# A change to a kernel

A Trainium2 kernel in Tile. Each change is traced through the code before it is run; then its result is given, and at the end why.

## The inputs

From the reference program:

~~~python
kernel_name = 'mk_prb_d1_jaxref_r4_5d60d1'
~~~

The reference program's inputs, by name, type and shape:

~~~text
L0_attn_x: float32 [2, 4096, 512]
L0_attn_W_to_kv: float32 [128, 512]
L0_attn_W_compress: float32 [64, 128]
L0_attn_ln_gamma: float32 [64]
L0_attn_ln_beta: float32 [64]
L0_attn_W_q_comp: float32 [64, 64]
L0_attn_W_kv_comp: float32 [128, 64]
L0_attn_W_comp2lat: float32 [128, 64]
L0_attn_W_out_res: float32 [512, 128]
L0_attn_b_out_res: float32 [512]
L0_ffn_router_w: float32 [16, 512]
L0_ffn_gate_w: float32 [16, 512, 256]
L0_ffn_up_w: float32 [16, 512, 256]
L0_ffn_down_w: float32 [16, 256, 512]
L0_ffn_shared_gate_w: float32 [512, 512]
L0_ffn_shared_up_w: float32 [512, 512]
L0_ffn_shared_down_w: float32 [512, 512]
~~~

## The kernel

This version passes the check below.

~~~python
from contextlib import ExitStack
import concourse.bass as bass
import concourse.tile as tile
from concourse import mybir
from concourse.masks import make_identity
from concourse._compat import with_exitstack
F32 = mybir.dt.float32
I32 = mybir.dt.int32
U32 = mybir.dt.uint32
AF = mybir.ActivationFunctionType
ALU = mybir.AluOpType
AX = mybir.AxisListType
DRAM = bass.MemoryType.DRAM
PSUM = bass.MemoryType.PSUM
SP = mybir.EngineType.SP
ORDERED = {mybir.EngineType.PE, mybir.EngineType.DVE, mybir.EngineType.Activation}
P = 128
NB, T, D = 2, 4096, 512
NTOK = NB * T
NT = NTOK // P
NG = NTOK // 512
GPB = T // 512
NPR = T // 256
NPA = 7
DC = 64
NE, FE, FS = 16, 256, 512
TOPK = 2
EPS = 1e-5
NEG = -1e30
SCALE = 1.0 / 8.0
SB = 256
NPF = -(-(NTOK * TOPK - NE * (SB - 1)) // SB)
NBLK = (NTOK * TOPK + NE * (P - 1)) // P
NSG = NBLK - 2 * NPF
NU = NPF + NSG
NSLOT = NBLK * P
NTAIL = 6
WBUFS = 3
GBUFS = 6
@with_exitstack
def tile_mla_then_moe(
    ctx: ExitStack,
    tc: tile.TileContext,
    x: bass.AP,
    W_to_kv: bass.AP,
    W_compress: bass.AP,
    ln_gamma: bass.AP,
    ln_beta: bass.AP,
    W_q_comp: bass.AP,
    W_kv_comp: bass.AP,
    W_comp2lat: bass.AP,
    W_out_res: bass.AP,
    b_out_res: bass.AP,
    router_w: bass.AP,
    gate_w: bass.AP,
    up_w: bass.AP,
    down_w: bass.AP,
    shared_gate_w: bass.AP,
    shared_up_w: bass.AP,
    shared_down_w: bass.AP,
    rope: bass.AP,
    out: bass.AP,
):
    nc = tc.nc
    mm, tr = nc.tensor.matmul, nc.tensor.transpose
    V, S, G = nc.vector, nc.scalar, nc.gpsimd
    dram = ctx.enter_context(tc.tile_pool(name="dram", bufs=1, space=DRAM))
    xn_d = dram.tile([NTOK, D + TOPK], F32, name="xn_d")
    acc_d = dram.tile([NTOK, D], F32, name="acc_d")
    y_d = dram.tile([NSLOT, D], F32, name="y_d")
    order_d = [dram.tile([NE * NTOK, 1], F32, name=f"order_d{t}") for t in range(4)]
    ps = ctx.enter_context(tc.tile_pool(name="ps", bufs=2, space=PSUM))
    def psA(name):
        return ps.tile([P, 2, 512], F32, tag="A", name=name)
    def psB(name):
        return ps.tile([P, 512], F32, tag="B", name=name)
    def psO(name, second=False):
        return ps.tile([P, 512], F32, tag="T" if second else "O", name=name, bufs=1)
    keep = ctx.enter_context(tc.tile_pool(name="keep", bufs=1))
    def kept(shape, dtype, name):
        return keep.tile(shape, dtype, tag=name, name=name)
    ident = kept([P, P], F32, "ident")
    make_identity(nc, ident)
    eps_t = kept([P, 1], F32, "eps_t")
    G.memset(eps_t, EPS)
    mask = kept([P, 512], F32, "mask")
    G.memset(mask, 0.0)
    G.affine_select(out=mask[:, 384:512], in_=mask[:, 384:512], compare_op=ALU.is_ge, fill=NEG,
                    base=0, pattern=[[-1, P]], channel_multiplier=1)
    qT = [kept([P, 512], F32, f"qT{h}") for h in range(GPB)]
    kT = [kept([P, 512], F32, f"kT{h}") for h in range(GPB)]
    vv = [kept([P, NB, 4, DC], F32, f"vv{h}") for h in range(GPB)]
    WO = kept([P, D], F32, "WO")
    rl = kept([P, NB, 2 * NPR], F32, "rl")
    pos_all = kept([P, TOPK, NT], U32, "pos_all")
    pos = [pos_all[:, k] for k in range(TOPK)]
    table = kept([P, NBLK], U32, "table")
    choice = kept([P, NBLK], F32, "choice")
    eb = kept([1, NU], I32, "eb")
    used = kept([1, 1], I32, "used")
    iot = kept([P, NBLK], F32, "iot")
    G.iota(iot, pattern=[[1, NBLK]], base=0, channel_multiplier=0, allow_small_or_imprecise_dtypes=True)
    at = ctx.enter_context(tc.tile_pool(name="at", bufs=2))
    tb = ctx.enter_context(tc.tile_pool(name="rt", bufs=1))
    ones = tb.tile([P, P], F32, name="ones")
    G.memset(ones, 1.0)
    tri = tb.tile([P, P], F32, name="tri")
    G.memset(tri, 1.0)
    G.affine_select(out=tri, in_=tri, compare_op=ALU.is_gt, fill=0.0, base=0,
                    pattern=[[1, P]], channel_multiplier=-1)
    oh = [tb.tile([P, NT, NE], F32, name=f"oh{k}") for k in range(TOPK)]
    ranks = tb.tile([P, TOPK, NT], F32, name="ranks")
    rank = [ranks[:, k] for k in range(TOPK)]
    run = tb.tile([P, NE], F32, name="run0")
    G.memset(run, 0.0)
    tok = tb.tile([P, NT, TOPK], F32, name="tok")
    pid = tb.tile([P, 1], F32, name="pid")
    G.iota(pid, pattern=[[1, 1]], base=0, channel_multiplier=1, allow_small_or_imprecise_dtypes=True)
    G.iota(tok, pattern=[[TOPK * P, NT], [1, TOPK]], base=0, channel_multiplier=TOPK, allow_small_or_imprecise_dtypes=True)
    ft2 = tb.tile([P, 1], F32, name="ft2")
    code = tb.tile([P, NE], F32, name="code")
    sums = [tb.tile([P, 2, NE], F32, name=f"sums{u}") for u in range(2)]
    codes = tb.tile([P, TOPK, NT], F32, name="codes")
    def offsets():
        cnt_i = tb.tile([P, NE], I32, name="cnt_i")
        V.tensor_copy(cnt_i, run)
        V.tensor_scalar(cnt_i, cnt_i, SB.bit_length() - 1, None, ALU.logical_shift_right)
        fr = tb.tile([P, 2, NE], F32, name="fr")
        V.tensor_copy(fr[:, 0, :], cnt_i)
        rem = tb.tile([P, NE], F32, name="rem")
        V.scalar_tensor_tensor(rem, fr[:, 0, :], -float(SB), run, ALU.mult, ALU.add)
        V.tensor_scalar(cnt_i, rem, float(P - 1), None, ALU.add)
        V.tensor_scalar(cnt_i, cnt_i, P.bit_length() - 1, None, ALU.logical_shift_right)
        V.tensor_copy(fr[:, 1, :], cnt_i)
        ca, cb = sums
        V.tensor_copy(ca, fr)
        s = 1
        while s < NE:
            V.tensor_copy(cb[:, :, 0:s], ca[:, :, 0:s])
            V.tensor_tensor(cb[:, :, s:], ca[:, :, s:], ca[:, :, 0:NE - s], ALU.add)
            ca, cb = cb, ca
            s *= 2
        V.tensor_scalar(ft2, ca[:, 0, NE - 1:NE], 2.0, None, ALU.mult)
        V.tensor_tensor(exc, ca, fr, ALU.subtract)
        V.scalar_tensor_tensor(code, fr[:, 0, :], 128.0, exc[:, 0, :], ALU.mult, ALU.add)
        V.scalar_tensor_tensor(off, fr[:, 0, :], -2.0, exc[:, 1, :], ALU.mult, ALU.add)
        V.tensor_scalar(off, off, ft2, None, ALU.add)
        V.scalar_tensor_tensor(code, code, 256.0, off, ALU.mult, ALU.add)
        sums[:] = [ca, cb]
    def offsets_of_tokens():
        for k in range(TOPK):
            (V if k == 0 else G).tensor_tensor(oh[k], oh[k], code.unsqueeze(1).to_broadcast([P, NT, NE]), ALU.mult)
        for k in range(TOPK):
            V.tensor_reduce(codes[:, k, :], oh[k], AX.X, ALU.add)
    def slots():
        ci = tb.tile([P, TOPK, NT], U32, name="ci")
        V.tensor_copy(ci, codes)
        part = tb.tile([P, TOPK, NT], U32, name="part")
        field = []
        for shift, bits in ((15, 7), (8, 7), (0, 8)):
            V.tensor_scalar(part, ci, shift, (1 << bits) - 1, ALU.logical_shift_right, ALU.bitwise_and)
            f_k = tb.tile([P, TOPK, NT], F32, name=f"field{shift}")
            V.tensor_copy(f_k, part)
            field.append(f_k)
        fF, fA, fB = field
        V.scalar_tensor_tensor(fF, fF, float(SB), ranks, ALU.mult, ALU.is_le)
        V.scalar_tensor_tensor(fB, fA, -2.0, fB, ALU.mult, ALU.add)
        V.tensor_tensor(fB, fB, fF, ALU.mult)
        V.scalar_tensor_tensor(fA, fA, float(SB), ranks, ALU.mult, ALU.add)
        V.scalar_tensor_tensor(fA, fB, float(P), fA, ALU.mult, ALU.add)
        V.tensor_copy(pos_all, fA)
    def blocks():
        ends = tb.tile([P, 2, NE], F32, name="ends_b")
        V.tensor_scalar(ends[:, 0], sums[0][:, 0, :], 2.0, None, ALU.mult)
        V.tensor_scalar(ends[:, 1], sums[0][:, 1, :], ft2, None, ALU.add)
        base = tb.tile([P, 2 * NE], F32, name="base_b")
        e64 = tb.tile([P, NE], F32, name="e64")
        V.tensor_scalar(e64, iot[:, 0:NE], float(NTOK // P), None, ALU.mult)
        V.scalar_tensor_tensor(base[:, 0:NE], exc[:, 0, :], -2.0, e64, ALU.mult, ALU.add)
        V.tensor_tensor(base[:, NE:], e64, off, ALU.subtract)
        step = tb.tile([P, 2 * NE - 1], F32, name="step_b")
        V.tensor_tensor(step, base[:, 1:], base[:, 0:2 * NE - 1], ALU.subtract)
        row_f = tb.tile([P, 2], F32, name="row_f")
        is_in = tb.tile([P, 2, 2 * NE - 1], F32, name="is_in")
        n_b = tb.tile([P, 2], F32, name="n_b")
        for u in range(2):
            V.tensor_scalar(n_b[:, u:u + 1], pid, float(u * P), None, ALU.add)
            V.scalar_tensor_tensor(is_in[:, u], ends.rearrange("p u e -> p (u e)")[:, 0:2 * NE - 1], n_b[:, u:u + 1], step,
                                   ALU.is_le, ALU.mult)
        V.tensor_reduce(row_f, is_in, AX.X, ALU.add)
        V.tensor_tensor(row_f, row_f, n_b, ALU.add)
        V.tensor_scalar(row_f, row_f, base[:, 0:1], float(NE * NTOK // P - 1), ALU.add, ALU.min)
        V.tensor_copy(row, row_f)
    row = tb.tile([P, 2], U32, name="row")
    exc = tb.tile([P, 2, NE], F32, name="exc")
    off = tb.tile([P, NE], F32, name="off")
    def experts_of_units():
        fb = tb.tile([P, 1], F32, name="fb")
        V.tensor_scalar(fb, pid, float(NPF), None, ALU.add)
        V.scalar_tensor_tensor(fb, pid, 2.0, fb, ALU.mult, ALU.min)
        ends = tb.tile([P, 2 * NE], F32, name="ends")
        V.tensor_scalar(ends[:, 0:NE], sums[0][:, 0, :], 2.0, None, ALU.mult)
        V.tensor_scalar(ends[:, NE:], sums[0][:, 1, :], ft2, None, ALU.add)
        V.tensor_scalar(ends, ends, fb, None, ALU.is_le)
        eu = tb.tile([P, 1], F32, name="eu")
        V.tensor_reduce(eu, ends, AX.X, ALU.add)
        over = tb.tile([P, 1], F32, name="over")
        V.tensor_tensor(over, fb, ft2, ALU.is_ge)
        V.scalar_tensor_tensor(eu, over, -float(NE), eu, ALU.mult, ALU.add)
        V.tensor_scalar(eu, eu, float(NE - 1), None, ALU.min)
        return eu
    def experts_to_row(eu):
        pt = psB("pt_eu")
        tr(pt[0:1, 0:P], eu, ident)
        V.tensor_tensor(used, sums[0][0:1, 1, NE - 1:NE], ft2[0:1, :], ALU.add)
        V.tensor_copy(eb, pt[0:1, 0:NU])
    def quarter(t, i, j):
        return t[:, 2 * i:2 * i + 2, j * 256:(j + 1) * 256]
    def held(eng, A, s):
        A11, A21, A12, A22 = quarter(A, 0, 0), quarter(A, 0, 1), quarter(A, 1, 0), quarter(A, 1, 1)
        eng.tensor_tensor(s[:, 1], A11, A21, ALU.subtract)
        eng.tensor_tensor(A21, A21, A22, ALU.add)
        eng.tensor_tensor(s[:, 0], A21, A11, ALU.subtract)
        eng.tensor_tensor(s[:, 2], A12, s[:, 0], ALU.subtract)
    def moved(eng, B, t):
        B11, B12, B21, B22 = quarter(B, 0, 0), quarter(B, 0, 1), quarter(B, 1, 0), quarter(B, 1, 1)
        eng.tensor_tensor(t[:, 1], B22, B12, ALU.subtract)
        eng.tensor_tensor(t[:, 0], t[:, 1], B11, ALU.add)
        eng.tensor_tensor(t[:, 2], t[:, 0], B21, ALU.subtract)
        eng.tensor_tensor(B12, B12, B11, ALU.subtract)
    def factors(A, s, B, t):
        return {1: (quarter(A, 0, 0), quarter(B, 0, 0)), 2: (quarter(A, 1, 0), quarter(B, 1, 0)),
                3: (s[:, 2], quarter(B, 1, 1)), 4: (quarter(A, 1, 1), t[:, 2]),
                5: (quarter(A, 0, 1), quarter(B, 0, 1)), 6: (s[:, 0], t[:, 0]), 7: (s[:, 1], t[:, 1])}
    def product(pieces, n):
        for o, fac in pieces:
            lhs, rhs = fac[n]
            for r in range(2):
                for c in range(2):
                    mm(out=o[:, r, :], lhsT=lhs[:, c, r * P:(r + 1) * P], rhs=rhs[:, c, :],
                       start=c == 0, stop=c == 1)
    with tc.tile_pool(name="p1w", bufs=1) as pw:
        gam = pw.tile([P, 1], F32, name="gam")
        bet = pw.tile([P, 1], F32, name="bet")
        RC = pw.tile([P, 4, NE + DC], F32, name="RC")
        Wqk = pw.tile([P, P], F32, name="Wqk")
        Wqk_r = pw.tile([P, P], F32, name="Wqk_r")
        WvT = pw.tile([P, DC], F32, name="WvT")
        b_bc = pw.tile([P, D], F32, name="b_bc")
        Wg = pw.tile([P, 4, FS], F32, name="Wg")
        Wu = pw.tile([P, 4, FS], F32, name="Wu")
        Wd = pw.tile([P, 4, D], F32, name="Wd")
        Wg_s, Wu_s, Wd_s = (pw.tile([P, 3, 2, 256], F32, name=f"W{k}_s") for k in "gud")
        with tc.tile_pool(name="p1", bufs=2) as p1:
            def kept_sum(k, name):
                return p1.tile([P, 2, 512], F32, tag=f"k{k}", name=name, bufs=1)
            def load_x(g):
                t = p1.tile([P, 4, D], F32, tag="x", name=f"x{g}")
                nc.sync.dma_start(
                    out=t, in_=x[g * 512:(g + 1) * 512, :].rearrange("(i p) d -> p i d", p=P)
                )
                return t
            def rstd_of(mv, n, name):
                r = p1.tile([P, n], F32, tag="rstd", name=name, bufs=4)
                S.activation(r, mv[:, :, 1], AF.Sqrt, bias=eps_t)
                V.reciprocal(r, r)
                return r
            def front(g, xt):
                st = p1.tile([P, 4, 6], F32, tag="st", name=f"st{g}")
                mv = p1.tile([P, 4, 2], F32, tag="mv", name=f"mv{g}")
                for i in range(4):
                    V.bn_stats(st[:, i, :], xt[:, i, :])
                    V.bn_aggr(mv[:, i, :], st[:, i, :])
                r = rstd_of(mv, 4, f"rx{g}")
                xn = p1.tile([P, 4, D + TOPK], F32, tag="xn", name=f"xn{g}", bufs=1)
                for i in range(4):
                    V.tensor_scalar(xn[:, i, 0:D], xt[:, i, :], mv[:, i, 0:1], r[:, i:i + 1],
                                    ALU.subtract, ALU.mult)
                G.tensor_tensor(xt, xt, b_bc.unsqueeze(1).to_broadcast([P, 4, D]), ALU.add)
                return (xn,)
            ranked = []
            def rank_of(g, idx8):
                nonlocal run
                j = slice(g * 4, g * 4 + 4)
                idf = p1.tile([P, 4, TOPK], F32, tag="idf", name=f"idf{g}")
                V.tensor_copy(idf, idx8[:, :, 0:TOPK])
                for k in range(TOPK):
                    V.tensor_tensor(oh[k][:, j, :], iot[:, 0:NE].unsqueeze(1).to_broadcast([P, 4, NE]),
                                    idf[:, :, k:k + 1].to_broadcast([P, 4, NE]), ALU.is_equal)
                both = p1.tile([P, 4, NE], F32, tag="both", name=f"both{g}")
                G.tensor_tensor(both, oh[0][:, j, :], oh[1][:, j, :], ALU.add)
                pt = psB(f"prk{g}")
                for u, W in enumerate((tri, ones)):
                    mm(out=pt[:, u * 64:(u + 1) * 64], lhsT=W, rhs=both.rearrange("p i e -> p (i e)"),
                       start=True, stop=True)
                sl = p1.tile([P, 4, NE], F32, tag="sl", name=f"sl{g}")
                for i in range(4):
                    V.tensor_tensor(sl[:, i, :], pt[:, i * NE:(i + 1) * NE], run, ALU.add)
                    nxt = tb.tile([P, NE], F32, tag="run", name=f"run{g}_{i}", bufs=3)
                    V.tensor_tensor(nxt, pt[:, 64 + i * NE:64 + (i + 1) * NE], run, ALU.add)
                    run = nxt
                for k in range(TOPK):
                    t = p1.tile([P, 4, NE], F32, tag="rkt", name=f"rkt{g}_{k}")
                    G.tensor_tensor(t, oh[k][:, j, :], sl, ALU.mult)
                    V.tensor_reduce(rank[k][:, j], t, AX.X, ALU.add)
                at_f = p1.tile([P, 4, TOPK], F32, tag="at_f", name=f"at_f{g}")
                V.scalar_tensor_tensor(at_f, idf, float(NTOK), ranks[:, :, j].rearrange("p k i -> p i k"),
                                       ALU.mult, ALU.add)
                at_u = p1.tile([P, 4, TOPK], U32, tag="at_u", name=f"at_u{g}")
                V.tensor_copy(at_u, at_f)
                def scatter():
                    for n in range(4 * TOPK):
                        i, k = n // TOPK, n % TOPK
                        G.indirect_dma_start(
                            out=order_d[n % 4], out_offset=bass.IndirectOffsetOnAxis(ap=at_u[:, i, k:k + 1], axis=0),
                            in_=tok[:, g * 4 + i, k:k + 1], in_offset=None)
                ranked.append(scatter)
            def group(g, xt, xn, cn, ahead):
                xnT = p1.tile([P, 4, 512], F32, tag="xnT", name=f"xnT{g}", bufs=1)
                for c in range(4):
                    pt = psB(f"pt{g}_{c}")
                    for i in range(4):
                        tr(pt[:, i * P:(i + 1) * P], xn[:, i, c * P:(c + 1) * P], ident)
                    (V.tensor_copy if c == 3 else S.copy)(xnT[:, c, :], pt)
                plc = psO(f"plc{g}")
                lc = plc.rearrange("p (i f) -> p i f", f=P)
                for i in range(4):
                    for c in range(4):
                        mm(out=lc[:, i, 0:NE + DC], lhsT=xnT[:, c, i * P:(i + 1) * P], rhs=RC[:, c, :],
                           start=(c == 0), stop=(c == 3))
                lg = p1.tile([P, 4, NE], F32, tag="lg", name=f"lg{g}")
                V.tensor_copy(lg, lc[:, :, 0:NE])
                st = p1.tile([P, 4, 6], F32, tag="st", name=f"stc{g}")
                mv = p1.tile([P, 4, 2], F32, tag="mv", name=f"mvc{g}")
                for i in range(4):
                    V.bn_stats(st[:, i, :], lc[:, i, NE:NE + DC])
                    V.bn_aggr(mv[:, i, :], st[:, i, :])
                r = rstd_of(mv, 4, f"rc{g}")
                b = g // GPB
                for i in range(4):
                    V.tensor_scalar(cn[:, i, b, :], lc[:, i, NE:NE + DC], mv[:, i, 0:1], r[:, i:i + 1],
                                    ALU.subtract, ALU.mult)
                top8 = p1.tile([P, 4, 8], F32, tag="top8", name=f"top8{g}")
                idx8 = p1.tile([P, 4, 8], U32, tag="idx8", name=f"idx8{g}")
                for i in range(4):
                    V.max(out=top8[:, i, :], in_=lg[:, i, :])
                    V.max_index(out=idx8[:, i, :], in_max=top8[:, i, :], in_values=lg[:, i, :])
                dl = p1.tile([P, 4, 1], F32, tag="dl", name=f"dl{g}")
                V.tensor_tensor(dl, top8[:, :, 1:2], top8[:, :, 0:1], ALU.subtract)
                S.activation(dl, dl, AF.Exp)
                ww = p1.tile([P, 4, 1], F32, tag="ww", name=f"ww{g}")
                V.tensor_scalar(ww, dl, 1.0, None, ALU.add)
                V.reciprocal(ww, ww)
                V.tensor_copy(xn[:, :, D:D + 1], ww)
                V.tensor_tensor(xn[:, :, D + 1:D + 2], dl, ww, ALU.mult)
                nxt = ahead()
                nc.sync.dma_start(
                    out=xn_d[g * 512:(g + 1) * 512, :].rearrange("(i p) d -> p i d", p=P), in_=xn
                )
                if nxt is None:
                    rank_of(g, idx8)
                    ranked.pop()()
                    project(g - GPB, cn)
                xs = p1.tile([P, 3, 2, 256], F32, tag="xs", name=f"xs{g}", bufs=1)
                if g == seq[0]:
                    other_weights()
                    no_choices()
                moved(V, xnT, xs)
                hT = p1.tile([P, 4, 512], F32, tag="hT", name=f"hT{g}", bufs=1)
                fac = [factors(W, s, xnT, xs) for W, s in ((Wg, Wg_s), (Wu, Wu_s))]
                def two(name):
                    t = psA(f"{name}{g}")
                    return t, [(t[:, u].rearrange("p (r t) -> p r t", r=2), fac[u]) for u in range(2)]
                def gated(t, i, j):
                    S.activation(t[:, 0], t[:, 0], AF.Silu)
                    V.tensor_tensor(quarter(hT, i, j), t[:, 0].rearrange("p (r t) -> p r t", r=2),
                                    t[:, 1].rearrange("p (r t) -> p r t", r=2), ALU.mult)
                k1, k2, k3 = (kept_sum(k, f"gs{k}_{g}") for k in range(3))
                def sent(n):
                    b, o = two(f"gu{n}_")
                    product(o, n)
                    return b
                S.copy(k1, sent(1))
                V.tensor_tensor(k2, k1, sent(6), ALU.add)
                V.tensor_tensor(k1, k1, sent(2), ALU.add)
                gated(k1, 0, 0)
                V.tensor_tensor(k3, k2, sent(7), ALU.add)
                b5 = sent(5)
                V.tensor_tensor(k2, k2, b5, ALU.add)
                k1 = kept_sum(0, f"gs3_{g}")
                V.tensor_tensor(k1, k3, b5, ALU.add)
                gated(k1, 1, 1)
                V.tensor_tensor(k3, k3, sent(4), ALU.subtract)
                gated(k3, 1, 0)
                b3 = sent(3)
                hs = p1.tile([P, 3, 2, 256], F32, tag="xs", name=f"hs{g}", bufs=1)
                V.tensor_tensor(hs[:, 0], quarter(hT, 1, 1), quarter(hT, 0, 0), ALU.subtract)
                V.tensor_tensor(k2, k2, b3, ALU.add)
                gated(k2, 0, 1)
                if nxt is not None:
                    rank_of(g, idx8)
                else:
                    offsets()
                    blocks()
                    experts_to_row(experts_of_units())
                if g == seq[2]:
                    zero = pw.tile([P, D], F32, name="zero")
                    G.memset(zero, 0.0)
                    for n in range(NBLK - NTAIL, NBLK):
                        nc.sync.dma_start(out=y_d[n * P:(n + 1) * P, :], in_=zero)
                if g == seq[0]:
                    moved(V, Wd, Wd_s)
                h11, h21, h12, h22 = (quarter(hT, i, j) for i in range(2) for j in range(2))
                V.tensor_tensor(hs[:, 0], hs[:, 0], h21, ALU.add)
                V.tensor_tensor(hs[:, 1], h11, h21, ALU.subtract)
                V.tensor_tensor(h21, h21, h22, ALU.add)
                V.tensor_tensor(hs[:, 2], h12, hs[:, 0], ALU.subtract)
                fac_d = factors(hT, hs, Wd, Wd_s)
                banks = {1: lambda n: psO(n, True), 2: psO, 4: lambda n: psA(n)[:, 0], 6: lambda n: psO(n, True),
                         7: lambda n: psA(n)[:, 0], 5: psO, 3: lambda n: psO(n, True)}
                def summed(n):
                    t = banks[n](f"pd{n}_{g}").rearrange("p (r d) -> p r d", r=2)
                    product([(t, fac_d)], n)
                    return t
                def onto_x(i, j, t):
                    xq = quarter(xt, i, j)
                    V.tensor_tensor(xq, xq, t, ALU.add)
                m1, m2, m3 = (kept_sum(k, f"ds{k}_{g}")[:, 0].rearrange("p (r d) -> p r d", r=2) for k in range(3))
                S.copy(m1, summed(1))
                onto_x(0, 0, summed(2))
                c4 = summed(4)
                V.tensor_tensor(quarter(xt, 1, 0), quarter(xt, 1, 0), c4, ALU.subtract)
                V.tensor_tensor(m2, m1, summed(6), ALU.add)
                onto_x(0, 0, m1)
                V.tensor_tensor(m3, m2, summed(7), ALU.add)
                c5 = summed(5)
                V.tensor_tensor(m2, m2, c5, ALU.add)
                onto_x(1, 1, c5)
                onto_x(1, 1, m3)
                onto_x(1, 0, m3)
                onto_x(0, 1, summed(3))
                onto_x(0, 1, m2)
                nc.sync.dma_start(
                    out=acc_d[g * 512:(g + 1) * 512, :].rearrange("(i p) d -> p i d", p=P), in_=xt
                )
                return nxt
            def project(h, cn):
                cs = p1.tile([P, 2, 512], F32, tag="cs", name=f"cs{h}", bufs=1)
                nc.sync.dma_start(out=cs, in_=rope[:, :, h * 512:(h + 1) * 512])
                ch = []
                for s in range(2):
                    pt = psB(f"ptc{h}_{s}")
                    src = cn
                    if s == 1:
                        src = p1.tile([P, 4, NB, DC], F32, tag="ro", name=f"cns{h}", bufs=1)
                        for b in range(NB):
                            S.copy(src[:, :, 1 - b, :], cn[:, :, b, :])
                    for i in range(4):
                        tr(pt[:, i * P:(i + 1) * P], src[:, i].rearrange("p b d -> p (b d)"), ident)
                    c = p1.tile([P, 512], F32, tag=f"chT{s}", name=f"chT{h}_{s}", bufs=1)
                    if s == 0:
                        V.tensor_scalar(c, pt, gam, bet, ALU.mult, ALU.add)
                    else:
                        S.activation(c, pt, AF.Identity, scale=gam, bias=bet)
                    ch.append(c)
                chT = ch[0]
                for w, dst in ((0, qT[h]), (DC, kT[h])):
                    qk = psA(f"qk{h}_{w}")
                    for u, W in enumerate((Wqk, Wqk_r)):
                        for b in range(NB):
                            o, e = slice(b * DC, (b + 1) * DC), slice((b ^ u) * DC, ((b ^ u) + 1) * DC)
                            mm(out=qk[o, u, :], lhsT=W[e, w:w + DC], rhs=ch[u][e, :], start=True, stop=True)
                    ro = p1.tile([P, 2, 512], F32, tag="ro", name=f"ro{h}_{w}", bufs=1)
                    V.tensor_tensor(ro, qk, cs, ALU.mult)
                    G.tensor_tensor(dst, ro[:, 0, :], ro[:, 1, :], ALU.add)
                pv = psA(f"pv{h}")
                for i in range(4):
                    for b in range(NB):
                        e = slice(b * DC, (b + 1) * DC)
                        mm(out=pv[:, b, i * DC:(i + 1) * DC], lhsT=chT[e, i * P:(i + 1) * P],
                           rhs=WvT[e, :], start=True, stop=True)
                S.copy(vv[h].rearrange("p b i d -> p b (i d)"), pv[:, :, 0:4 * DC])
            seq = [b * GPB + h for h in range(GPB) for b in range(NB)]
            x_first = load_x(seq[0])
            ka, kb, kc = (kept_sum(k, f"pro{k}") for k in range(3))
            wtk, wsum = ka[:, 0], ka[:, 1]
            wor, rw = kb[:, 0].rearrange("p (c l) -> p c l", c=4), kb[0:NE, 1]
            kc = kc.rearrange("p u f -> p (u f)")
            kc_z = p1.tile([P, NE * NTOK // P], F32, tag="ro", name="zeros", bufs=1)
            wcm, wcmT = kc[0:DC, 0:P], kc[:, P:P + DC]
            wqk = kc[:, 2 * P:3 * P].rearrange("p (u d) -> p u d", u=2)
            wcl = kc[:, 3 * P:4 * P].rearrange("p (u d) -> p u d", u=2)
            wv = kc[0:DC, 4 * P:5 * P].rearrange("p (u d) -> p u d", u=2)
            S.dma_start(out=rw, in_=router_w)
            S.dma_start(out=wtk, in_=W_to_kv)
            S.dma_start(out=wcm, in_=W_compress)
            nc.sync.dma_start(out=Wg, in_=shared_gate_w.rearrange("(c p) f -> p c f", p=P))
            nc.sync.dma_start(out=Wu, in_=shared_up_w.rearrange("(c p) f -> p c f", p=P))
            nc.sync.dma_start(out=Wd, in_=shared_down_w.rearrange("(c p) f -> p c f", p=P))
            nc.sync.dma_start(out=wor, in_=W_out_res.rearrange("(c p) l -> p c l", p=P))
            nc.sync.dma_start(out=b_bc, in_=b_out_res.partition_broadcast(P))
            for u in range(2):
                nc.sync.dma_start(out=wqk[0:DC, u, :], in_=W_q_comp)
                nc.sync.dma_start(out=wqk[DC:P, u, :], in_=W_kv_comp[0:DC, :])
                nc.sync.dma_start(out=wv[:, u, :], in_=W_kv_comp[DC:P, :])
                nc.sync.dma_start(out=wcl[:, u, :], in_=W_comp2lat)
                nc.sync.dma_start(out=gam[u * DC:(u + 1) * DC, :], in_=ln_gamma.unsqueeze(1))
                nc.sync.dma_start(out=bet[u * DC:(u + 1) * DC, :], in_=ln_beta.unsqueeze(1))
            pt = psB("pt_rw")
            for c in range(4):
                tr(pt[:, c * NE:(c + 1) * NE], rw[:, c * P:(c + 1) * P], ident[:NE, :NE])
            V.tensor_copy(RC[:, :, 0:NE], pt[:, 0:4 * NE].rearrange("p (c e) -> p c e", e=NE))
            pt = psB("pt_wcm")
            tr(pt[:, 0:DC], wcm, ident[:DC, :DC])
            V.tensor_copy(wcmT, pt[:, 0:DC])
            pt = psB("pt_wc")
            for c in range(4):
                mm(out=pt[:, c * DC:(c + 1) * DC], lhsT=wtk[:, c * P:(c + 1) * P], rhs=wcmT,
                   start=True, stop=True)
            V.tensor_copy(RC[:, :, NE:], pt[:, 0:4 * DC].rearrange("p (c e) -> p c e", e=DC))
            def other_weights():
                held(V, Wg, Wg_s)
                held(V, Wu, Wu_s)
                pt = psB("pt_qk")
                tr(pt[:, 0:P], wqk.rearrange("p u d -> p (u d)"), ident)
                tr(pt[:, P:P + DC], wv.rearrange("p u d -> p (u d)"), ident[:DC, :DC])
                V.tensor_copy(Wqk, pt[:, 0:P])
                V.tensor_copy(WvT, pt[:, P:P + DC])
                for h in (0, DC):
                    V.tensor_scalar(Wqk_r[:, h:h + 32], Wqk[:, h + 32:h + 64], -1.0, None, ALU.mult)
                    V.tensor_copy(Wqk_r[:, h + 32:h + 64], Wqk[:, h:h + 32])
                pt = psB("pt_wor")
                for c in range(4):
                    tr(pt[:, c * P:(c + 1) * P], wor[:, c, :], ident)
                V.tensor_tensor(wsum, pt, wtk, ALU.add)
                pt = psB("pt_wo")
                mm(out=pt, lhsT=wcl.rearrange("p u d -> p (u d)"), rhs=wsum, start=True, stop=True)
                V.tensor_copy(WO, pt)
            def no_choices():
                V.memset(kc_z, 0.0)
                for t in range(4):
                    nc.sync.dma_start(out=order_d[t].rearrange("(p f) o -> p (f o)", p=P), in_=kc_z)
            cur = (x_first, *front(seq[0], x_first))
            cn = None
            for n, g in enumerate(seq):
                def ahead(n=n):
                    if n + 1 == len(seq):
                        return None
                    t = load_x(seq[n + 1])
                    return (t, *front(seq[n + 1], t))
                if g < GPB:
                    cn = p1.tile([P, 4, NB, DC], F32, tag="cn", name=f"cn{g}")
                cur = group(g, *cur, cn, ahead)
                if g >= GPB and g != seq[-1]:
                    project(g - GPB, cn)
                while ranked:
                    ranked.pop()()
    waiting = []
    def exps(n, upto=None):
        while waiting and (n > 0 or (upto is not None and min(waiting)[0] <= upto)):
            e = min(waiting)
            waiting.remove(e)
            e[2]()
            n -= 1
    def wait_for_turn(key, f):
        wait_for_turn.count += 1
        waiting.append((key, wait_for_turn.count, f))
    wait_for_turn.count = 0
    def bank_pair(name):
        t = psA(name)
        return t[:, 0, :], t[:, 1, :]
    turns = [0, 0]
    def bank_of_three(name):
        got = []
        for b in range(NB):
            k = turns[0] % 3
            got.append(psO(f"{name}_{b}", True) if k == 2 else psB(f"{name}_{b}"))
            turns[0] += 1
        return got
    def copies(p):
        turns[1] += 1
        return V.tensor_copy if turns[1] % (5 if p + 1 < NPR else 2) == 0 else S.copy
    def two_banks(name):
        return [psB(f"{name}_{u}") for u in range(2)]
    def score_steps(E_tile, p, banks=bank_pair):
        rows = ([], [])
        steps = []
        for i in range(2):
            qb = 2 * p + i
            n = (qb + 1) * P
            nch = (n + 511) // 512
            mx = at.tile([P, NB, 8], F32, tag="mx", name=f"mx{qb}", bufs=4)
            sm = at.tile([P, NB, 4], F32, tag="sm", name=f"sm{qb}", bufs=4)
            nb = at.tile([P, NB], F32, tag="nb", name=f"nb{qb}", bufs=4)
            def chunk(c, i=i, qb=qb, n=n, nch=nch, mx=mx, sm=sm, nb=nb):
                w = min(512, n - c * 512)
                if c % 2 == 0:
                    rows[i].append(E_tile(p, f"E{qb}_{c}"))
                E = rows[i][c // 2]
                sc = banks(f"s{qb}_{c}")
                q = qT[p // 2][:, (qb % 4) * P:(qb % 4 + 1) * P]
                for b in range(NB):
                    e = slice(b * DC, (b + 1) * DC)
                    mm(out=sc[b][:, 0:w], lhsT=q[e, :], rhs=kT[c][e, 0:w], start=True, stop=True)
                o = (c % 2) * 512
                for b in range(NB):
                    dst, m = E[:, b, o:o + w], mx[:, b, c:c + 1]
                    if c == nch - 1:
                        V.tensor_tensor_reduce(out=dst, in0=sc[b][:, 0:w], in1=mask[:, 512 - w:], scale=SCALE,
                                               scalar=NEG, op0=ALU.add, op1=ALU.max, accum_out=m)
                    else:
                        V.tensor_scalar(dst, sc[b][:, 0:w], SCALE, None, ALU.mult, ALU.max, accum_out=m)
                if c < nch - 1:
                    return
                V.tensor_reduce(nb, mx[:, :, 0:nch], AX.X, ALU.max, negate=True)
                def piece(c, b, last):
                    w = min(1024, n - c * 1024)
                    E = rows[i][c][:, b, 0:w]
                    S.activation(E, E, AF.Exp, bias=nb[:, b:b + 1], accum_out=sm[:, b, c:c + 1])
                    if last:
                        r = rl[:, :, qb]
                        V.tensor_reduce(r, sm[:, :, 0:len(rows[i])], AX.X, ALU.add)
                        V.reciprocal(r, r)
                for c in range(len(rows[i])):
                    for b in range(NB):
                        last = c == len(rows[i]) - 1 and b == NB - 1
                        wait_for_turn((p, c), lambda c=c, b=b, last=last: piece(c, b, last))
            for c in range(nch):
                steps.append(lambda c=c, chunk=chunk: chunk(c))
        return rows, steps
    H = P // 2
    def attention(E_tile, first, last, rows, extras, banks, copies, E_read=lambda t: None):
        late = []
        def turn(p, js, eT, n):
            pt = banks(f"et{p}_{js[0]}")
            for u, j in enumerate(js):
                for b in range(NB):
                    for i in range(1 if j == n - 1 else 0, 2):
                        o = u * 256 + (b * 2 + i) * H
                        for h in range(2):
                            e = slice(h * H, (h + 1) * H)
                            tr(pt[h][:, o:o + H],
                               rows[i][j // 8][e, b, (j % 8) * P:(j % 8 + 1) * P], ident[e, e])
            for h in range(2):
                copy = copies(p)
                dst = eT.rearrange("p u h b i q -> p (u h) (b i q)")
                if js[1] < n - 1:
                    copy(dst[:, h:h + 3:2, :], pt[h].rearrange("p (u c) -> p u c", u=2))
                else:
                    copy(dst[:, h, :], pt[h][:, 0:256])
                    copy(eT[:, 1, h, :, 1, :],
                         pt[h][:, 256:].rearrange("p (b i q) -> p b i q", b=NB, i=2)[:, :, 1, :])
        def products(p, oT, js, eT, n):
            for u, j in enumerate(js):
                for b in range(NB):
                    o, e = oT[b * DC:(b + 1) * DC, 0:256], eT[:, u, :, b]
                    if j == n - 1:
                        o, e = o.rearrange("d (h i q) -> d h i q", h=2, i=2)[:, :, 1], e[:, :, 1]
                    else:
                        e = e.rearrange("p h i q -> p h (i q)")
                    mm(out=o, lhsT=vv[j // 4][:, b, j % 4, :], rhs=e, start=(j == 0), stop=(j == n - 1))
            if js[-1] == n - 1:
                V.tensor_copy(
                    qT[p // 2][:, (p % 2) * 256:(p % 2 + 1) * 256].rearrange("d (i h q) -> d i h q", i=2, h=2),
                    oT[:, 0:256].rearrange("d (h i q) -> d i h q", h=2, i=2))
        for p in range(first, last):
            nxt, steps = score_steps(E_tile, p + 1, bank_pair) if p + 1 < last else (None, [])
            oT = psO(f"oT{p}")
            more = extras(p)
            n, M = 2 * p + 2, p + 1
            early = max(1, M - 2)
            pieces = sum(NB * -(-(n + 1 + i) // 8) for i in (0, 1)) if p + 1 < last else 0
            turn_of = 0.0
            for m in range(M):
                js = [2 * m, 2 * m + 1]
                exps(0, (p, min(js[1] + 2, n - 1) // 8))
                eT = at.tile([P, 2, 2, NB, 2, H], F32, tag="eT", name=f"eT{p}_{m}", bufs=2)
                turn(p, js, eT, n)
                for j in js:
                    if j % 8 == 7 or j == n - 1:
                        for i in range(2):
                            E_read(rows[i][j // 8])
                for f in more[len(more) * m // M:len(more) * (m + 1) // M]:
                    if f:
                        f()
                if m < early:
                    for f in steps[len(steps) * m // early:len(steps) * (m + 1) // early]:
                        f()
                turn_of = min(turn_of + pieces / M, 2.0)
                exps(int(turn_of), (p + 1, 0) if m == M - 1 else None)
                turn_of -= int(turn_of)
                if late:
                    late.pop()()
                late.append(lambda p=p, oT=oT, js=js, eT=eT, n=n: products(p, oT, js, eT, n))
            rows = nxt
        late.pop()()
    ring_k = ctx.enter_context(tc.tile_pool(name="rk", bufs=4))
    on_way = tc.tile_pool(name="wx", bufs=1)
    wx = on_way.__enter__()
    ring_a = tc.tile_pool(name="ra", bufs=4)
    ra_ = ring_a.__enter__()
    def E_of(pool, name):
        return pool.tile([P, NB, 1024], F32, tag="E", name=name)
    def E_first(p, name):
        return E_of(ring_k if p % 2 or p == 0 else ra_, name)
    in_block = []
    def pick_blocks():
        for t in range(4):
            for u, w in ((0, P), (1, NBLK - P)):
                b = ra_.tile([P, P], F32, tag=f"in{t}{u}", name=f"in_block{t}{u}", bufs=1)
                G.indirect_dma_start(
                    out=b[0:w, :], out_offset=None, in_=order_d[t].rearrange("(n p) o -> n (p o)", p=P),
                    in_offset=bass.IndirectOffsetOnAxis(ap=row[0:w, u:u + 1], axis=0))
                in_block.append((u, w, b))
    assert NPA % 2 == 1
    pick_blocks()
    in_order = tc.manual_schedule(engines=ORDERED)
    in_order.__enter__()
    rows, todo = score_steps(E_first, 0, bank_pair)
    for f in todo:
        f()
    exps(9)
    n_single = NSG - NTAIL
    single_steps = [[(NPF + n, 2 * NPF + n) for n in range(m, min(m + 2, n_single))]
                    for m in range(0, n_single, 2)]
    steps2 = []
    for n in range(NPF):
        steps2.append([(n, 2 * n), (n, 2 * n + 1)])
        due = len(single_steps) * (n + 1) // NPF - len(single_steps) * n // NPF
        steps2 += single_steps[len(steps2) - n - 1:][:due]
    units = list(dict.fromkeys(u for step in steps2 for u, _ in step))
    flow = [(NPF + n, 2 * NPF + n) for n in range(NSG - NTAIL, NSG)]
    tail = [flow[n:n + 2] for n in range(0, len(flow), 2)]
    n_usual = len(steps2)
    steps2 += tail
    weights = {}
    gathered = {}
    def fetch(u):
        e = nc.values_load(
            eb[0:1, u:u + 1], engines=[SP], min_val=0, max_val=NE - 1,
            skip_runtime_bounds_check_because="a count of at most 16 flags, held to 15 on the chip",
        )
        k = len(weights) % (WBUFS + 1)
        pool, bufs = (wx, WBUFS) if k < WBUFS else (ex, 1)
        wgu = pool.tile([P, 4, 2 * FE], F32, tag="wgu", name=f"wgu{u}", bufs=bufs)
        wdn = pool.tile([P, 2, D], F32, tag="wdn", name=f"wdn{u}", bufs=bufs)
        nc.sync.dma_start(
            out=wgu[:, :, 0:FE],
            in_=gate_w[bass.ds(e, 1), :, :].rearrange("e (c p) f -> p (e c) f", p=P))
        nc.sync.dma_start(
            out=wgu[:, :, FE:],
            in_=up_w[bass.ds(e, 1), :, :].rearrange("e (c p) f -> p (e c) f", p=P))
        nc.sync.dma_start(
            out=wdn,
            in_=down_w[bass.ds(e, 1), :, :].rearrange("e (c p) f -> p (e c) f", p=P))
        weights[u] = wgu, wdn
    def fetch_for(t, upto=NU):
        todo = ([u for u, _ in steps2[t]] if t < n_usual else []) if upto == NU else units[:upto]
        for u in todo:
            if u not in weights:
                fetch(u)
    def gather_for(t, late=False):
        for _, n in steps2[t] if t < n_usual or late else []:
            x_n = wx.tile([P, D + TOPK], F32, tag="xg", name=f"xg{n}", bufs=GBUFS)
            G.indirect_dma_start(
                out=x_n, out_offset=None, in_=xn_d,
                in_offset=bass.IndirectOffsetOnAxis(ap=table[:, n:n + 1], axis=0))
            gathered[n] = x_n
    def table_done(ptab):
        both = tb.tile([P, NBLK], U32, name="both")
        V.tensor_copy(both, ptab[:, 0:NBLK])
        V.tensor_scalar(table, both, 1, None, ALU.logical_shift_right)
        V.tensor_scalar(both, both, 1, None, ALU.bitwise_and)
        V.tensor_copy(choice, both)
    def turn_table():
        ptab = psO("ptab", second=True)
        for v in range(2):
            of_v = [b for u, _, b in in_block if u == v]
            w = (P, NBLK - P)[v]
            for t, b in enumerate(of_v):
                mm(out=ptab[:, v * P:v * P + w], lhsT=b[0:w, :], rhs=ident[0:w, 0:w], start=(t == 0), stop=(t == 3))
        return ptab
    def table_of():
        ptab = turn_table()
        table_done(ptab)
    filling = {0: [lambda: fetch_for(0, WBUFS)],
               2: [table_of, lambda: [gather_for(t) for t in range(GBUFS // 2)]],
               3: [offsets_of_tokens], 4: [slots]}
    def fill(p):
        return filling.get(p, [])
    attention(E_first, 0, NPA, rows, fill, bank_of_three, copies)
    ring_a.__exit__(None, None, None)
    with tc.tile_pool(name="ex", bufs=2) as ex:
        fetch_for(1)
        xts = {}
        acts = {}
        slot_w = {}
        def x_T(t):
            xt = ex.tile([P, 4, 2, P], F32, tag="xt", name=f"xt{t}")
            pt = [psB(f"pxt{t}_{h}").rearrange("p (c v s) -> p c v s", c=4, v=2) for h in range(2)]
            rows = [gathered.pop(n) for _, n in steps2[t]]
            for c in range(4):
                for v, x_n in enumerate(rows):
                    for h in range(2):
                        e = slice(h * H, (h + 1) * H)
                        tr(pt[h][:, c, v, :], x_n[e, c * P:(c + 1) * P], ident[e, e])
            w = len(rows)
            for h in range(2):
                V.tensor_copy(xt[:, :, 0:w, h * H:(h + 1) * H], pt[h][:, :, 0:w, :])
            for (_, n), x_n in zip(steps2[t], rows):
                w = ex.tile([P, 1], F32, tag="sw", name=f"sw{n}", bufs=10)
                V.tensor_tensor(w, x_n[:, D + 1:D + 2], x_n[:, D:D + 1], ALU.subtract)
                V.scalar_tensor_tensor(w, w, choice[:, n:n + 1], x_n[:, D:D + 1], ALU.mult, ALU.add)
                slot_w[n] = w
            xts[t] = xt
        def gate_up(t):
            xt = xts.pop(t)
            blocks = steps2[t]
            w = len(blocks) * P
            pg = psA(f"pg{t}").rearrange("p g (f s) -> p g f s", f=2)
            if blocks[0][0] == blocks[-1][0]:
                parts = [(blocks[0][0], slice(0, w), xt.rearrange("p c v t -> p c (v t)")[:, :, 0:w])]
            else:
                parts = [(u, slice(v * P, (v + 1) * P), xt[:, :, v, :]) for v, (u, _) in enumerate(blocks)]
            for u, at_s, x_u in parts:
                for g in range(2):
                    for f in range(2):
                        for c in range(4):
                            mm(out=pg[:, g, f, at_s], lhsT=weights[u][0][:, c, g * FE + f * P:g * FE + (f + 1) * P],
                               rhs=x_u[:, c, :], start=(c == 0), stop=(c == 3))
            sg = ex.tile([P, 2, 2 * P], F32, tag="sg", name=f"esg{t}")
            h = ex.tile([P, 2, 2 * P], F32, tag="h", name=f"eh{t}")
            S.activation(sg[:, :, 0:w], pg[:, 0, :, 0:w], AF.Silu)
            V.tensor_tensor(h[:, :, 0:w], sg[:, :, 0:w], pg[:, 1, :, 0:w], ALU.mult)
            acts[t] = h
        def down(t):
            hT = acts.pop(t)
            py = psA(f"py{t}")
            for v, (u, n) in enumerate(steps2[t]):
                for c in range(2):
                    mm(out=py[:, v, :], lhsT=hT[:, c, v * P:(v + 1) * P], rhs=weights[u][1][:, c, :],
                       start=(c == 0), stop=(c == 1))
            for v, (_, n) in enumerate(steps2[t]):
                y = ex.tile([P, D], F32, tag="y", name=f"y{n}", bufs=4)
                S.activation(y, py[:, v, :], AF.Copy, scale=slot_w.pop(n))
                S.dma_start(out=y_d[n * P:(n + 1) * P, :], in_=y)
        rows, todo = score_steps(E_first, NPA, two_banks)
        half = len(todo) // 2
        t0 = n_usual - 6 - len(todo)
        for t in range(2):
            x_T(t)
        for t in range(n_usual + 1):
            if t < n_usual:
                fetch_for(t + 2)
                if t:
                    gather_for(t - 1 + GBUFS // 2)
                gate_up(t)
            if t0 <= t < t0 + len(todo):
                todo[t - t0]()
            if t:
                down(t - 1)
            if t >= t0 + half:
                exps(1)
            if t + 2 < n_usual:
                x_T(t + 2)
        more_than_usual = nc.values_load(used[0:1, 0:1], min_val=0, max_val=NBLK,
                                         skip_runtime_bounds_check_because="a sum of block counts that cannot exceed NBLK")
        with tc.If(more_than_usual > NBLK - NTAIL):
            for t in range(n_usual, len(steps2)):
                for u, _ in steps2[t]:
                    fetch(u)
                gather_for(t, True)
                x_T(t)
                gate_up(t)
                down(t)
    on_way.__exit__(None, None, None)
    rb_ = ctx.enter_context(tc.tile_pool(name="rb", bufs=8))
    fin = ctx.enter_context(tc.tile_pool(name="fin", bufs=2))
    live = []
    def E_rest(p, name):
        pool = rb_ if sum(t[0] is rb_ for t in live) < 8 else ring_k
        t = E_of(pool, name)
        live.append((pool, t))
        return t
    def E_read(t):
        live[:] = [e for e in live if e[1] is not t]
    parts = {}
    def load_parts(p):
        if p >= NPR:
            return
        tiles = {}
        for i in range(2):
            for b in range(NB):
                j = b * (NT // NB) + 2 * p + i
                t = fin.tile([P, D], F32, tag="ac", name=f"fac{j}", bufs=12)
                nc.sync.dma_start(out=t, in_=acc_d[j * P:(j + 1) * P, :])
                y = t if i == 0 else fin.tile([P, D], F32, tag="yy", name=f"fyy{j}", bufs=4)
                tiles[i, b] = j, t, y
        for k in range(TOPK):
            for j, t, y in tiles.values():
                G.indirect_dma_start(
                    out=y, out_offset=None, in_=y_d,
                    in_offset=bass.IndirectOffsetOnAxis(ap=pos[k][:, j:j + 1], axis=0),
                    compute_op=ALU.bypass if y is not t and k == 0 else ALU.add)
        parts[p] = tiles
    def combine(p, i):
        if i == 0:
            load_parts(p + 2)
        qb = 2 * p + i
        po = psA(f"po{qb}")
        for b in range(NB):
            e = slice(b * DC, (b + 1) * DC)
            mm(out=po[:, b, :], lhsT=qT[p // 2][e, (qb % 4) * P:(qb % 4 + 1) * P], rhs=WO[e, :],
               start=True, stop=True)
        for b in range(NB):
            j, a, y = parts[p][i, b]
            V.scalar_tensor_tensor(a, po[:, b, :], rl[:, b, qb:qb + 1], a, ALU.mult, ALU.add)
            if y is not a:
                V.tensor_tensor(a, a, y, ALU.add)
            nc.sync.dma_start(out=out[j * P:(j + 1) * P, :], in_=a)
    due = {}
    for c in range(NPR - 1):
        for i in range(2):
            due[6 + 7 * c + 3 * i] = (c, i)
    ends = {p: (p + 1) * (p + 2) // 2 - NPA * (NPA + 1) // 2 for p in range(NPA, NPR)}
    assert all(7 * c + 6 >= ends.get(c, 0) for c in range(NPR - 1)) and max(due) < ends[NPR - 1]
    def sums_of(p):
        first = ends[p] - (p + 1)
        return [lambda x=x: combine(*due[x]) if x in due else None for x in range(first, ends[p])]
    live += [(ring_k, t) for r in rows for t in r]
    for p in range(2):
        load_parts(p)
    attention(E_rest, NPA, NPR, rows, sums_of, bank_of_three, copies, E_read)
    for i in range(2):
        combine(NPR - 1, i)
    in_order.__exit__(None, None, None)
_INS = [
    'L0_attn_x', 'L0_attn_W_to_kv', 'L0_attn_W_compress', 'L0_attn_ln_gamma', 'L0_attn_ln_beta',
    'L0_attn_W_q_comp', 'L0_attn_W_kv_comp', 'L0_attn_W_comp2lat', 'L0_attn_W_out_res',
    'L0_attn_b_out_res', 'L0_ffn_router_w', 'L0_ffn_gate_w', 'L0_ffn_up_w', 'L0_ffn_down_w',
    'L0_ffn_shared_gate_w', 'L0_ffn_shared_up_w', 'L0_ffn_shared_down_w',
]
def _rope():
    import numpy as np
    inv = (np.float32(1.0) / np.float32(10000.0) ** (np.arange(0, DC, 2, dtype=np.float32) / np.float32(DC))).astype(np.float32)
    f = np.arange(T, dtype=np.float32)[None, :] * inv[:, None]
    c, s = np.cos(f), np.sin(f)
    return np.ascontiguousarray(np.stack([np.tile(c, (4, 1)), np.tile(s, (4, 1))], axis=1).astype(np.float32))
def kernel(**inputs):
    import numpy as np
    import concourse.bacc as bacc
    from concourse.bass_utils import run_bass_kernel_spmd as run
    nc = bacc.Bacc("TRN2", target_bir_lowering=False, num_devices=1)
    given = {name: np.ascontiguousarray(inputs[name]) for name in _INS}
    shape = given['L0_attn_x'].shape
    given['L0_attn_x'] = given['L0_attn_x'].reshape(NTOK, D)
    given['rope'] = _rope()
    arrays, args = {}, []
    for name, a in given.items():
        arrays[f"in_{name}_dram"] = a
        args.append(nc.dram_tensor(f"in_{name}_dram", a.shape, mybir.dt.from_np(a.dtype), kind="ExternalInput").ap())
    args.append(nc.dram_tensor("out_0_dram", (NTOK, D), F32, kind="ExternalOutput").ap())
    with tile.TileContext(nc) as tc:
        tile_mla_then_moe(tc, *args)
    r = run(nc, [arrays], core_ids=[0])
    return r.results[0]["out_0_dram"].reshape(shape)
~~~

## The check

Each version is built for the chip and then run in the instruction-level simulator with its race detector on. The run must end, and the outputs must be finite and agree with the reference within bounds. A version can fail by a data race, a semaphore race, a deadlock, NaN or inf, wrong values, a read of memory that it has not written, or a refusal by the build. The simulator fills memory that was never written with NaN and refuses most reads of bytes that still belong to an earlier tile. Tile gives a tile its slot at its first write; tiles of one tag take their slots in the order in which the code first writes them, while other ready work may be reordered; a deadlock over slots is found when the kernel is built.

## Change 1, to the kernel above

~~~diff
--- before.py
+++ after.py
@@ -631,6 +631,7 @@
     H = P // 2
     def attention(E_tile, first, last, rows, extras, banks, copies, E_read=lambda t: None):
         late = []
+        count = [0]
         def turn(p, js, eT, n):
             pt = banks(f"et{p}_{js[0]}")
             for u, j in enumerate(js):
@@ -674,7 +675,7 @@
             for m in range(M):
                 js = [2 * m, 2 * m + 1]
                 exps(0, (p, min(js[1] + 2, n - 1) // 8))
-                eT = at.tile([P, 2, 2, NB, 2, H], F32, tag="eT", name=f"eT{p}_{m}", bufs=2)
+                eT = turned_E.tile([P, 2, 2, NB, 2, H], F32, tag="eT", name=f"eT{p}_{m}")
                 turn(p, js, eT, n)
                 for j in js:
                     if j % 8 == 7 or j == n - 1:
@@ -689,11 +690,16 @@
                 turn_of = min(turn_of + pieces / M, 2.0)
                 exps(int(turn_of), (p + 1, 0) if m == M - 1 else None)
                 turn_of -= int(turn_of)
-                if late:
-                    late.pop()()
                 late.append(lambda p=p, oT=oT, js=js, eT=eT, n=n: products(p, oT, js, eT, n))
+                count[0] += 1
+                if count[0] % 2 == 0:
+                    for f in late[:-1]:
+                        f()
+                    del late[:-1]
             rows = nxt
-        late.pop()()
+        for f in late:
+            f()
+    turned_E = ctx.enter_context(tc.tile_pool(name="te", bufs=3))
     ring_k = ctx.enter_context(tc.tile_pool(name="rk", bufs=4))
     on_way = tc.tile_pool(name="wx", bufs=1)
     wx = on_way.__enter__()
@@ -892,7 +898,7 @@
         for i in range(2):
             for b in range(NB):
                 j = b * (NT // NB) + 2 * p + i
-                t = fin.tile([P, D], F32, tag="ac", name=f"fac{j}", bufs=12)
+                t = fin.tile([P, D], F32, tag="ac", name=f"fac{j}", bufs=10)
                 nc.sync.dma_start(out=t, in_=acc_d[j * P:(j + 1) * P, :])
                 y = t if i == 0 else fin.tile([P, D], F32, tag="yy", name=f"fyy{j}", bufs=4)
                 tiles[i, b] = j, t, y
~~~

### Trace

1. The diff, hunk by hunk.
 - `count = [0]`: a Python counter per call of `attention`.
 - `eT` moves from pool `at` (bufs=2) to pool `turned_E`, tag "eT", three slots.
 - The `late.pop()()` per turn becomes a drain of `late[:-1]` on even counts. This touches PSUM tag "O" (`oT`), `eT`, `vv` and the `qT` copy.
 - The flush after the loop runs every closure left.
 - `turned_E` is a pool "te", opened before `ring_k`.
 - Tag "ac" in `fin` goes from 12 slots to 10.

2. Names. `attention` reads `turned_E` as a closure variable. It is bound in the enclosing function before `attention(E_first, 0, NPA, ...)` is called. The lambda binds `p, oT, js, eT, n` as defaults, so a closure run two turns later still uses its own tiles. Nothing is left unbound.

3. The drain by hand, counting turns from 1.
 - Turn 1: late=[1].
 - Turn 2: [1,2], runs 1, leaves [2].
 - Turn 3: [2,3].
 - Turn 4: [2,3,4], runs 2 and 3, leaves [4].
 - Turn 5: [4,5]. Turn 6 runs 4 and 5.
 - The first call has 1+2+...+7 = 28 turns, so [28] is left and the flush runs it.
 - The second has 8+...+16 = 108 turns, so [108] is left and flushed.
 Every product runs once, in creation order.

4. Are three `eT` slots enough, given that `turn` writes `eT` before the drain of the same turn? At turn 4, `eT`2 and 3 are unread and 4 is written: three live. `eT`4 takes the slot of 1, whose products were issued in turn 2. At turn 5 the slot of 2 is needed, and its products were issued at the end of turn 4. At turn 6 the slot of 3 is needed, also read in turn 4. The pattern repeats every two turns. PE, DVE and ACT keep code order under `manual_schedule(engines=ORDERED)`, and every wait of a copy on an old reader points to a matmul earlier in that order. No cycle arises here.

5. Tag "O" has one bank. `oT = psO(...)` is called at the start of p, while products of p-1 may be pending, but the slot comes at the first write, which is the matmul with `start=(j == 0)`. Turn 4 is p=2, m=0 (turn 1 is p=0, turns 2–3 are p=1), and its drain runs both turns of p=1: m=0 starts `oT1`, m=1 ends it and copies it into `qT`. `oT0` was copied in turn 2. In any drain that crosses a pair, the DVE copy of the old `oT` is issued before the first matmul of the next. The bank is handed over in order. `bank_of_three` uses tags "B" and "T", the scores issued in `attention` use "A", and `ptab` uses "T"; none use "O".

6. Accumulation state. The batches for b=0 and b=1 write partitions 0–63 and 64–127 of the bank, separate quadrants. The PSUM page of the Trainium skill says that the clearing done by a first matmul acts on the bank within the quadrants written, so one group does not clear the other. Transposes interposed between products go to other banks. Sums over j stay in sequence.

7. Does the later `qT` copy reach a reader too late, or overwrite a query still needed? Pair p writes columns (p%2)*256 onward of `qT[p//2]`, the queries of p itself. Its scores were issued during pair p-1, before any product of p. Scores of p+1 read other columns. For p=7, scored in the expert phase, the columns are 256–511 of `qT[3]`, and p=6 wrote 0–255 before, in the flush. Queries are safe.

8. `combine(c, i)` reads `qT` as attention output. `due` puts it at turn 6+7c+3i of the second call; `ends` for c=7..14 is 8, 17, 27, 38, 50, 63, 77, 92. The turns 7c+6 are 55, 62, 69, 76, 83, 90, 97, 104. The smallest margin is 12 turns, at c=14, while products now lag by at most two turns. Pairs below 7 finished in the first call. The last combines, for c=15, follow the flush. Each read finds its copy earlier in code.

9. The E tiles. Their readers are the transposes in `turn`, not `products`, and `E_read` follows `turn`. The delay does not lengthen any E slot.

10. Tag "ac" with 10 slots. `combine(p, 0)` calls `load_parts(p + 2)` before it uses the tiles of p: 4+4+4 = 12 wanted. With p=0, tiles 1–8 are live, 9 and 10 have slots, and 11 and 12 wait for tiles 1 and 2, the i=0 tiles of p=0. Could the blocked loads on SP stand ahead of the `out` stores that release 1 and 2? SP and GpSimd are not in `ORDERED`, so the stores, ready once DVE finishes, may be scheduled ahead of loads that have no slot.

11. What the stores need: `po`, `rl`, and tile 1 loaded and gathered in `load_parts(0)`. None of that depends on tile 11. A gather for parts 2 that waits on GpSimd holds back only parts 2 and later. Tile 13, from `load_parts(3)` in `combine(1, 0)`, takes the slot of tile 3, released by `combine(0, 1)`, which comes earlier. At the last load, parts 15 in `combine(13, 0)`, tiles 63 and 64 need tiles 53 and 54, the i=0 tiles of p=13, released in that same combine. "yy" wants 6 with 4 slots and is unchanged; its release goes through DVE adds only. The slot graph has no cycle.

12. Space, in bytes per partition. `eT` is 2·2·2·2·64·4 = 4096. In the last phase `at` loses 8192, "te" adds 12288, and "ac" loses 2·2048 = 4096: net 0. Its total is about 56704 (`keep`) + 512 (`at`) + 16000 (`rt`) + 12288 + 32768 (`rk`) + 65536 (`rb`) + 20480 + 8192 = 212480, against about 208 KiB, and equal to the total before.

13. The middle phases grow by 4096. Base through `rk` is 118272; `wx` is 24576+12288+12480 = 49344, giving 167616. With `ra` (32768+4096) this is 204480. With `ex` (12288+8192+320+4096+4096+8192 = 37184) it is 204800. Both lie about 8 KiB below the limit. The first phase shrinks by 8192.

14. Partial writes: the last turn of a pair leaves `eT[:, 1, h, :, 0, :]` unwritten, and `products` takes `e[:, :, 1]` for j == n-1, so a rotated slot exposes no stale bytes.

15. Weighing: no certain fault emerged. The riskiest new access is the load of the 11th "ac" tile, closed by `ORDERED` leaving SP out, so that the store releasing its slot can go first; next is `eT` at turn 4, closed by three slots. The forecast is that the check passes, with a remaining doubt over slot scheduling on SP.

Verdict before the run: it passes the check (chance of passing: 88 in 100).

### Result

The version passed the check. It also gave the right result on a Trainium2 chip.

## Why change 1 passed

A near version deadlocked:

~~~text
DeadlockException: Deadlock detected!
Tile xg98_6787 (needed by I-6790, InstDMACopy from kernel.py::771) is waiting for a slot of tag 'xg' of pool 'wx' (bufs=6); all of that tag's slots are held by xg0_5869, xg1_5873, xg2_5877, xg3_5881, xg4_5885, xg5_5889.
Tile eT3_1_5954 (needed by I-5973, InstTensorCopy from kernel.py::649) is waiting for a slot of tag 'eT' of pool 'te' (bufs=3); all of that tag's slots are held by eT2_1_5812, eT2_2_5850, eT3_0_5913.
Tile s9_2_5987 (needed by I-5988, InstMatmult from kernel.py::604) is waiting for a slot of tag 'A' of pool 'ps' (bufs=2); all of that tag's slots are held by s9_0_5976, s9_1_5981.
[cut]
~~~

From that version to this one:

~~~diff
--- before.py
+++ after.py
@@ -693,8 +693,8 @@
                 late.append(lambda p=p, oT=oT, js=js, eT=eT, n=n: products(p, oT, js, eT, n))
                 count[0] += 1
-                if count[0] % 2 == 0 and count[0] > 2:
-                    for f in late[:2]:
+                if count[0] % 2 == 0:
+                    for f in late[:-1]:
                         f()
-                    del late[:2]
+                    del late[:-1]
             rows = nxt
         for f in late:
~~~

The place most easily broken is tag "eT" of pool "te", three slots, because `turn(p, js, eT, n)` writes a new tile before the drain of that same turn. The lines that keep it right are `if count[0] % 2 == 0:` and `for f in late[:-1]:`. Turn 6 issues the products of turns 4 and 5, so at turn 8 only the tiles of 6 and 7 are unread and the third slot comes free through matmuls earlier in order.

The near version first drained at turn 4, two closures at a time: turn 6 issued 3 and 4. At turn 8 the tiles of 5, 6 and 7 are unread. These are the message's holders `eT2_1`, `eT2_2`, `eT3_0`, and `eT3_1` is the fourth.

Turns 4 and 6 had the same shortage, but copies 7, 8, 11 and 12 go to `S.copy`, so likely only ScalarE waited. Copy 15, in turn 8, goes to `V.tensor_copy`. The score steps of that turn fill `s9_0` and `s9_1`; `s9_2` needs a tag "A" slot that VectorE must free, behind the waiting copy. TensorE, held in code order by `ORDERED`, never reaches the products that release "eT". The rule comes from the code and the message. The `xg98` wait is likely a consequence.

The trace in hindsight. The forecast was right. Step 4 decided it: at most three tiles live, and each reused slot was read by products issued in an earlier turn. Its check at turn 4 carries over to turn 8, where the near version stuck. The turn counts 28 and 108, the margin of 12 turns, and the totals 212480, 204480 and 204800 all recount. No step of it fails. Steps 10 and 11 rested on a guess about the scheduler, that stores on SP may go ahead of loads without a slot; the pass settles that ten "ac" slots do not deadlock here. Step 15 ranked that load above the "eT" slots, while the near version's message names "eT".

To carry over. When consumers are deferred and issued in batches, count the tiles still unread at the moment the next one is written, before that turn's drain. If they fill every slot, check whether the in-order engine that waits must also free something the consumers' engine needs first.
